# A change to a kernel

A Trainium2 kernel in raw Bass. Each change is traced through the code before it is run; then its result is given, and at the end why.

## The kernel

This version passes the check below. Parts that the changes do not touch are left out, as marked.

~~~python
import math
from collections import namedtuple
from contextlib import ExitStack
import numpy as np
import concourse.bass as bass
from concourse import mybir
F32 = mybir.dt.float32
F32R = mybir.dt.float32r
I32 = mybir.dt.int32
U8 = mybir.dt.uint8
ACT = mybir.ActivationFunctionType
ALU = mybir.AluOpType
P = 128
# ... lines 14 to 16 left out
ROUND = 1.5 * 2.0**23
TWO_PI = 2.0 * math.pi
PI_A = 6.28125
PI_B = float(np.float32(np.round((TWO_PI - PI_A) * 2**20) / 2**20))
PI_C = TWO_PI - PI_A - PI_B
DMA = 16
def at_least(eng, sem, count):
    if isinstance(count, int) and count <= 0:
        return
    eng.wait_ge(sem, count)
def variance(dve, st, part, mean, ve, stats_ok, done, var_ready, n, rows):
    even, odd, half = st[:, :, 0:3], st[:, :, 3:6], rows // 2
    at_least(dve, *stats_ok)
    dve.tensor_tensor(part[:, 0, :], even[:, :, 1], odd[:, :, 1], ALU.subtract)
    dve.tensor_tensor(part[:, 1, :], even[:, :, 2], odd[:, :, 2], ALU.add)
    dve.tensor_tensor(part[:, 2, :], even[:, :, 1], odd[:, :, 1], ALU.add).then_inc(done, 1)
    at_least(dve, done, n * 3 + 1)
    dve.tensor_tensor(part[:, 3, :], part[:, 0, :], part[:, 0, :], ALU.mult)
    dve.tensor_scalar(mean, part[:, 2, :], 0.5, None, ALU.mult).then_inc(done, 1)
    at_least(dve, done, n * 3 + 2)
    dve.scalar_tensor_tensor(out=part[:, 0, :], in0=part[:, 3, :], scalar=half / 2.0, in1=part[:, 1, :],
# ... lines 38 to 127 stand in the diff
            def then(ins):
# ... lines 129 to 135 stand in the diff
            then(dve.tensor_tensor(col[:, 2:3], col[:, 1:2], q_hi[:, :].bitcast(F32), ALU.subtract))
            then(dve.scalar_tensor_tensor(out=col[:, 3:4], in0=q_hi[:, :].bitcast(F32), scalar=-NUM_STEPS,
                                          in1=col[:, 0:1], op0=ALU.mult, op1=ALU.add))
            then(dve.scalar_tensor_tensor(out=col[:, 4:5], in0=col[:, 2:3], scalar=-NUM_STEPS,
                                          in1=col[:, 3:4], op0=ALU.mult, op1=ALU.add))
            then(dve.scalar_tensor_tensor(out=col[:, 5:6], in0=col[:, 4:5], scalar=1.0 / NUM_STEPS,
# ... lines 142 to 183 stand in the diff
    HG = P // HD
    G = H // HG
    PAIRS, SLOTS = B // 2, 2 * G
    wq, wk, wv, wo = w
# ... lines 188 to 200 stand in the diff
        v = sb("v", [P, 2, 2, DM])
        bias = sb("bias", [P, 2, H, S])
        mask = sb("mask", [P, 2, S], U8)
# ... lines 204 to 207 left out
        pT = sb("pT", [P, 2, HG, P])
        cT = [sb(f"cT_{n}", [P, G, P], F32R) for n in ("hi", "lo")]
# ... lines 210 to 229 stand in the diff
        qk_done, score_ready, max_done, nmax_ready, exp_done = sem("qk_done"), sem("score_ready"), sem("max_done"), sem("nmax_ready"), sem("exp_done")
        rinv_ready, prob_ready = sem("rinv_ready"), sem("prob_ready")
# ... lines 232 to 248 stand in the diff
        def _(sp):
            def load_bias(q, b):
                at_least(sp, score_ready, (q - 1) * SLOTS + (G * b + G))
                for half in (slice(0, H // 2), slice(H // 2, H)):
                    sp.dma_start(bias[:, b, half, :], bias_rows[:, bass.ds(q * 2 + b, 1), half, :]).then_inc(bias_in[b], DMA)
                sp.dma_start(mask[:, b, :], mask_rows[:, bass.ds(q * 2 + b, 1), :]).then_inc(mask_in[b], DMA)
            def spread_k(q, b):
                at_least(sp, k_split, q * G + G)
                at_least(sp, qk_done, (q - 1) * SLOTS + (G * b + G))
                for j in range(HG):
                    rows = slice(HD * j, HD * j + HD)
                    sp.dma_start(kbd[b][rows, :, :, j, :].bitcast(F32), kT[rows, :, :, b * P:(b + 1) * P].bitcast(F32)).then_inc(kbd_in[b], DMA)
            def store(q, b):
                at_least(sp, r_ready, q * 2 + (b + 1))
                sp.dma_start(r_rows[:, bass.ds(q * 2 + b, 1), :], rout[:, b, :]).then_inc(r_out[b], DMA)
            def step(p, u, on):
                if on.attn:
# ... lines 266 to 273 stand in the diff
                                 .to_broadcast([P, 2, 2 * DM])).then_inc(adab_in, DMA)
                if on.prev:
                    store(p - 1, 0)
                if on.proj:
                    load_bias(p + 1, 0)
                    spread_k(p + 1, 0)
                if on.prev:
                    store(p - 1, 1)
# ... lines 282 to 285 left out
        def _(pool):
            def add_mask(q, b, g):
                at_least(pool, bias_in[b], (q + 1) * (2 * DMA))
                at_least(pool, neg_ready[b], q + 1)
                heads = slice(HG * g, HG * g + HG)
                pool.tensor_tensor(bias[:, b, heads, :], bias[:, b, heads, :],
                                   mneg[:, b, :].unsqueeze(1).to_broadcast([P, HG, S]), ALU.add).then_inc(bias_ready[b], 1)
            def normalize_p(t, i):
                at_least(pool, rinv_ready, t + 1)
# ... lines 295 to 305 stand in the diff
                for n in range(SLOTS):
                    b, g = n // G, n % G
                    if on.attn and n or on.prev and n == 0:
                        normalize_p(p * SLOTS + n - 1, (g - 1) % 2)
                    if g == 0 and on.attn:
                        add_mask(p, b, G - 1)
                    if g and b == 0 and on.attn:
                        add_mask(p, 1, g - 1)
                    if g and b == 1 and on.proj:
                        add_mask(p + 1, 0, g - 1)
# ... lines 316 to 336 stand in the diff
                act.activation(kf[:, g % 2, :], psD[g % 2][:, 0:2 * P], ACT.Identity,
                               bias=bk_c[:, g:g + 1]).then_inc(k_copied, 1)
            def copy_q(q, g):
                at_least(act, q_done, q * G + (g + 1))
                at_least(act, q_split, q * G + (g - 1))
                act.activation(qf[:, g % 2, :], psD[(g + 1) % 2 if g < 2 else 1][:, 0:2 * P], ACT.Identity,
                               bias=bq_s[:, g:g + 1], scale=HD ** -0.5).then_inc(q_copied, 1)
            def copy_pT(t, i):
                at_least(act, pt_done, t + 1)
                at_least(act, pv_done, t - 1)
                act.activation(pT[:, i, :, :], psP[i][:, :, :], ACT.Copy).then_inc(pt_copied, 1)
            def exps(t, g):
                at_least(act, nmax_ready, t + 1)
                for j in range(HG):
                    last = act.activation(s[:, g % 2, j, :], s[:, g % 2, j, :], ACT.Exp,
                                          bias=nmx[:, g % 2, j:j + 1], accum_out=sums[:, g % 2, j:j + 1])
                last.then_inc(exp_done, 1)
            def step(p, u, on):
                for n in range(SLOTS):
                    b, g = n // G, n % G
# ... lines 357 to 364 stand in the diff
                        copy_q(p + 1, 2 * n - 10)
                    if on.attn:
                        exps(t, g)
                    if on.proj and n in (2, 3):
                        copy_k(p + 1, 2 * n - 3)
                    if on.proj and n in (5, 7):
                        copy_q(p + 1, n - 4)
# ... lines 372 to 394 stand in the diff
                dve.tensor_tensor(v[:, u, b, :], psD[1 - b][:, :], bv_bc[:, :], ALU.add).then_inc(v_ready, 1)
            def scores(p, t, b, g):
# ... lines 397 to 399 left out
                dve.tensor_tensor(s[:, g % 2, :, :], psS[g % 2][:, :, :], bias[:, b, HG * g:HG * g + HG, :],
                                  ALU.add).then_inc(score_ready, 1)
# ... lines 402 to 404 left out
                dve.tensor_scalar(nmx[:, g % 2, :], mx[:, g % 2, :], -1.0, None, ALU.mult).then_inc(nmax_ready, 1)
# ... lines 406 to 409 left out
            def negate_mask(q, b):
                at_least(dve, mask_in[b], (q + 1) * DMA)
                at_least(dve, bias_ready[b], q * G)
                dve.tensor_scalar(mneg[:, b, :], mask[:, b, :], LOWEST, None, ALU.mult).then_inc(neg_ready[b], 1)
# ... lines 414 to 438 stand in the diff
                    t = p * SLOTS + n
                    if on.attn and n or on.prev and n == 0:
                        invert(t - 1, (g - 1) % 2)
                    if n == 0 and on.attn:
                        split_q(p, 3)
                    if n == 1 and on.prev:
                        add_residual(p - 1, 1 - u, 0)
                    if n == 2 and on.proj:
                        add_bv(p + 1, 1 - u, 0)
                    if n == 5 and on.prev:
                        add_residual(p - 1, 1 - u, 1)
                    if on.attn:
                        scores(p, t, b, g)
                    if n == 0 and on.attn:
# ... lines 453 to 460 stand in the diff
                        context(p, 0)
                    if on.proj:
                        for gg in {3: (0, 1), 4: (2, 3)}.get(n, ()):
                            split_k(p + 1, gg)
# ... lines 465 to 477 stand in the diff
            def three(out, stat, moving, start, stop):
                (sh, sl), (mh, ml) = stat, moving
# ... lines 480 to 490 stand in the diff
                    at_least(pe, kbd_in[b], (p + 1) * (HG * DMA))
                if b == 0:
                    at_least(pe, q_split, p * G + (g + 1))
                at = slice(b * P, (b + 1) * P)
                three(psS[g % 2][:, :, :], [x[:, g, at] for x in qT], [kbd[b][:, i, g, :, :] for i in range(2)],
                      True, True).then_inc(qk_done, 1)
            def transpose_p(t, i):
                at_least(pe, prob_ready, t + 1)
                at_least(pe, pt_copied, t - 1)
                for j in range(HG):
                    last = pe.transpose(psP[i][:, j, :], s[:, i, j, :], ident[:, :])
                last.then_inc(pt_done, 1)
            def pv(q, t, u, b, g):
# ... lines 504 to 507 left out
                for j in range(HG):
                    h = HG * g + j
                    last = pe.matmul(psC[HD * j:HD * j + HD, g, :], v[:, u, b, h * HD:(h + 1) * HD],
                                     pT[:, g % 2, j, :], start=True, stop=True, tile_position=(0, HD * j))
# ... lines 512 to 518 stand in the diff
                                 c == 0, c == CH - 1)
                if chunks[-1] == CH - 1:
# ... lines 521 to 527 stand in the diff
                last.then_inc(done, 1)
            def project_o(q, b):
                at_least(pe, ctx_split, q * 2 + (b + 1))
                for c in range(CH):
                    last = three(psD[0][:, :], [x[:, c, :] for x in cT], [m[:, c, :] for m in wo], c == 0, c == CH - 1)
                last.then_inc(o_done, 1)
# ... lines 534 to 551 stand in the diff
                if n == 2 and on.proj:
                    if on.prev:
# ... lines 554 to 578 left out
                if n == 6 and on.proj:
                    at_least(pe, q_copied, q * G + 1)
                    project_t(q, 2, wq, 1, q_done)
                    at_least(pe, q_copied, q * G + 2)
                    project_v(q, 1, range(CH // 2))
                if n == 7 and on.proj:
# ... lines 585 to 590 stand in the diff
                    t = p * SLOTS + n
                    if on.attn:
                        qk(p, t, b, g)
                    dense(p, n, on)
                    if on.attn and n or on.prev and n == 0:
                        transpose_p(t - 1, (g - 1) % 2)
                    if n == 1 and on.prev:
                        for g in (G - 2, G - 1):
                            pv(p - 1, t - 1 - G + g, 1 - u, 1, g)
                    if n in (3, 5, 7) and on.attn:
                        for m in (n - 3, n - 2):
                            pv(p, p * SLOTS + m, u, m // G, m % G)
            run(pe, step)
def feed_block(nc, d, resid, ident, out):
    B, S, DM = d["x"].shape
    FF = d["W1"].shape[1]
    CH, J = DM // P, FF // P
    NB = 4
    GROUPS, ROWS = B // NB, NB * P
    with ExitStack() as ctx:
        sb = lambda name, shape, dt=F32: ctx.enter_context(nc.sbuf_tensor(name, shape, dt))
        sem = lambda name: ctx.enter_context(nc.semaphore(name))
        w1 = [sb(f"w1_{n}", [P, CH, FF], F32R) for n in ("hi", "lo")]
        w2 = [sb(f"w2_{n}", [P, J, DM], F32R) for n in ("hi", "lo")]
# ... lines 615 to 617 left out
        st, part, mean, ve, rstd, expo = (sb("st2", [P, NB, 6]), sb("part2", [P, 4, NB]), sb("mean2", [P, NB]), sb("ve2", [P, NB]),
# ... lines 619 to 621 left out
        hT = [sb(f"hT_{n}", [P, CH, ROWS], F32R) for n in ("hi", "lo")]
        gf = sb("gf", [P, 2, ROWS])
        gT = [sb(f"gT_{n}", [P, 2, ROWS], F32R) for n in ("hi", "lo")]
        psH = [ctx.enter_context(nc.psum_tensor(f"psH{i}", [P, ROWS], F32)) for i in range(2)]
        psY = [ctx.enter_context(nc.psum_tensor(f"psY{i}", [P, DM], F32)) for i in range(NB)]
        psX = [ctx.enter_context(nc.psum_tensor(f"psX2{i}", [P, CH, P], F32)) for i in range(2)]
        cols_in, rows_in, r_in, y_out = sem("cols_in"), sem("rows_in"), [sem(f"r_in{i}") for i in range(2)], [sem(f"y_out{i}") for i in range(2)]
        w_in = [sem(f"raw_in{i}") for i in range(2)]
        w_hi, w_ready = sem("w_hi"), sem("w_ready")
        expo_ok, bn_done, part_done, var_ready, rstd_ready, hn_ready, b2_added = (
            sem("expo_ok2"), sem("bn_done2"), sem("part_done2"), sem("var_ready2"), sem("rstd_ready2"), sem("hn_ready"), sem("b2_added"))
        xt_done, xt_copied, h_hi, h_split = sem("xt_done2"), sem("xt_copied2"), sem("h_hi"), sem("h_split")
# ... lines 634 to 725 left out
            def statistics(n, u, k):
                at_least(dve, r_in[u], (done_before(n, u) + 1) * DMA)
                dve.bn_stats(st[:, k, :], r[:, u, k, :]).then_inc(bn_done, 1)
# ... lines 729 to 789 left out
        def _(pe):
# ... lines 791 to 795 left out
            def transpose_h(n, b):
# ... lines 797 to 800 left out
                last.then_inc(xt_done, 1)
            def up(n, j, first):
# ... lines 803 to 810 left out
                last.then_inc(up_done, 1)
            def down(n, j):
                at_least(pe, g_split, n * J + (j + 1))
                for b in range(NB):
                    if j == 0:
                        at_least(pe, y_ready, (n - 1) * NB + (b + 1))
                    last = three(psY[b][:, :], [x[:, j % 2, b * P:(b + 1) * P] for x in gT],
                                 [m[:, j, :] for m in w2], j == 0, j == J - 1)
                last.then_inc(down_done, 1)
# ... lines 820 to 830 left out
def layer(nc, d, out):
    B, S, DM = d["x"].shape
    CH, H = DM // P, d["bias"].shape[1]
    assert S == P and DM == 4 * P and H == 16 and B % 4 == 0
    resid = nc.dram_tensor("resid", [B, S, DM], F32, kind="Internal").ap()
    ada_rows = nc.dram_tensor("ada_rows", [B, 2 * DM], F32, kind="Internal").ap()
    with ExitStack() as whole:
        ident = whole.enter_context(nc.sbuf_tensor("ident", [P, P], F32))
# ... lines 839 to 849 stand in the diff
                                "W1", "b1", "W2", "b2", "g2", "beta2")}
def kernel(**inputs):
# ... lines 852 to 858 left out
    half = arrays["in_x"].shape[2] // 2
# ... lines 860 to 866 left out
~~~

## The check

Each version is built for the chip and then run in the instruction-level simulator with its race detector on. The run must end, and the outputs must be finite and agree with the reference within bounds. A version can fail by a data race, a semaphore race, a deadlock, NaN or inf, wrong values, a read of memory that it has not written, or a refusal by the build. The simulator fills memory that was never written with NaN and refuses most reads of bytes that still belong to an earlier tile.

## Change 1, to the kernel above

~~~diff
--- before.py
+++ after.py
@@ -38,90 +38,168 @@
                              op0=ALU.mult, op1=ALU.add).then_inc(done, 1)
     at_least(dve, done, n * 3 + 3)
     dve.tensor_scalar(ve, part[:, 0, :], 1.0 / rows, EPS, ALU.mult, ALU.add).then_inc(var_ready, 1)
-def setup_block(nc, d, w, adaT, ada_rows, ident, bq_s, bk_c, bv_bc, kbd):
+def split(dve, hi, lo, of, hi_sem, done, n):
+    dve.tensor_copy(hi, of).then_inc(hi_sem, 1)
+    at_least(dve, hi_sem, n + 1)
+    dve.tensor_tensor(lo, of, hi.bitcast(F32), ALU.subtract).then_inc(done, 1)
+class FirstNorm:
+    def __init__(self, nc, ctx, x, ident, psX):
+        sb = lambda name, shape, dt=F32: ctx.enter_context(nc.sbuf_tensor(name, shape, dt))
+        sem = lambda name: ctx.enter_context(nc.semaphore(name))
+        B, _, DM = x.shape
+        self.DM, self.CH, self.ident, self.psX = DM, DM // P, ident, psX
+        self.rows = x.rearrange("b s n -> s b n")
+        self.xin, self.xn = sb("xin", [P, 2, DM]), sb("xn", [P, 2, DM])
+        self.st, self.part = sb("st", [P, 2, 6]), sb("part", [P, 4, 2])
+        self.mean, self.ve, self.rstd, self.expo = sb("mean", [P, 2]), sb("ve", [P, 2]), sb("rstd", [P, 2]), sb("expo", [P, 2])
+        self.adaT = sb("adaT", [P, 2 * self.CH, B])
+        self.xTf = sb("xTf", [P, self.CH, P])
+        self.xT = [sb(f"xT_{n}", [P, self.CH, 2 * P], F32R) for n in ("hi", "lo")]
+        self.x_in, self.bn_done, self.part_done, self.var_ready, self.rstd_ready, self.xn_ready = (
+            sem("x_in"), sem("bn_done"), sem("part_done"), sem("var_ready"), sem("rstd_ready"), sem("xn_ready"))
+        self.xt_done, self.xt_copied, self.x_hi, self.x_split = sem("xt_done"), sem("xt_copied"), sem("x_hi"), sem("x_split")
+        self.res_ready, self.q_done = sem("res_ready"), sem("q_done")
+    def load(self, sp, q):
+        at_least(sp, self.xn_ready, q * 2)
+        sp.dma_start(self.xin[:, :, :], self.rows[:, bass.ds(q * 2, 2), :]).then_inc(self.x_in, DMA)
+    def statistics(self, dve, q):
+        at_least(dve, self.x_in, (q + 1) * DMA)
+        at_least(dve, self.xn_ready, q * 2)
+        for b in range(2):
+            dve.bn_stats(self.st[:, b, :], self.xin[:, b, :]).then_inc(self.bn_done, 1)
+        at_least(dve, self.rstd_ready, q)
+        variance(dve, self.st, self.part, self.mean[:, :], self.ve[:, :], (self.bn_done, q * 2 + 2),
+                 self.part_done, self.var_ready, q, self.DM)
+    def root(self, pool, q):
+        at_least(pool, self.var_ready, q + 1)
+        pool.tensor_tensor(self.rstd[:, :], self.ve[:, :], self.expo[:, :], ALU.pow).then_inc(self.rstd_ready, 1)
+    def normalize(self, dve, q, b):
+        at_least(dve, self.rstd_ready, q + 1)
+        at_least(dve, self.xt_done, q * 2)
+        at_least(dve, self.res_ready, q * 2)
+        dve.tensor_scalar(self.xn[:, b, :], self.xin[:, b, :], self.mean[:, b:b + 1], self.rstd[:, b:b + 1],
+                          ALU.subtract, ALU.mult).then_inc(self.xn_ready, 1)
+    def transpose(self, pe, q, b):
+        at_least(pe, self.xn_ready, q * 2 + (b + 1))
+        at_least(pe, self.xt_copied, q * 2 + b)
+        for c in range(self.CH):
+            last = pe.transpose(self.psX[:, c, :], self.xn[:, b, c * P:(c + 1) * P], self.ident[:, :])
+        last.then_inc(self.xt_done, 1)
+    def copy(self, act, q, b):
+        at_least(act, self.xt_done, q * 2 + (b + 1))
+        at_least(act, self.x_split, q * 2 + b)
+        at = bass.ds(q * 2 + b, 1)
+        for c in range(self.CH):
+            last = act.activation(self.xTf[:, c, :], self.psX[:, c, :], ACT.Identity,
+                                  scale=self.adaT[:, c, at], bias=self.adaT[:, self.CH + c, at])
+        last.then_inc(self.xt_copied, 1)
+    def split(self, dve, q, b):
+        at_least(dve, self.xt_copied, q * 2 + (b + 1))
+        at_least(dve, self.q_done, q * 4)
+        at = slice(b * P, (b + 1) * P)
+        split(dve, self.xT[0][:, :, at], self.xT[1][:, :, at], self.xTf[:, :, :], self.x_hi, self.x_split, q * 2 + b)
+def setup_block(nc, d, w, norm, ada_rows, bq_s, bk_c, bv_bc, kbd, raw_o, wo_in):
     B, DM = d["x"].shape[0], d["x"].shape[2]
     HALF, CH, HD = DM // 2, DM // P, DM // 16
+    assert 2 * B == P
+    ident = norm.ident
     with ExitStack() as ctx:
         sb = lambda name, shape, dt=F32: ctx.enter_context(nc.sbuf_tensor(name, shape, dt))
         sem = lambda name: ctx.enter_context(nc.semaphore(name))
-        raw = [sb(f"raw_{n}", [P, CH, DM]) for n in ("q", "k", "v", "o")]
+        names = "vkq"
+        raw = [sb(f"raw_{n}", [P, CH, DM]) for n in names]
+        split_w = [w["qkvo".index(n)] for n in names]
         w_ada = sb("w_ada", [P, CH, 2 * DM])
-        b_ada = sb("b_ada", [B, 2 * DM])
+        b_ada = sb("b_ada", [P, 2 * CH])
         bo_bc = sb("bo_bc", [B, DM])
         bq_raw = sb("bq_raw", [P, CH])
-        t_int = sb("t_int", [B, 1], I32)
-        col = sb("col", [B, 8])
-        q_hi = sb("q_hi", [B, 1], F32R)
-        freqs = sb("freqs", [B, HALF])
-        angle = sb("angle", [B, HALF])
-        turns = sb("turns", [B, 2, HALF])
-        rest = sb("rest", [B, 2, HALF])
-        emb = sb("emb", [B, DM])
-        expm = sb("expm", [B, DM])
-        gate = sb("gate", [B, DM])
-        embT = sb("embT", [P, CH, B])
-        ada = sb("ada", [B, 2 * DM])
+        t_int = sb("t_int", [P, 1], I32)
+        col = sb("col", [P, 8])
+        quarter = sb("quarter", [P, 2])
+        q_hi = sb("q_hi", [P, 1], F32R)
+        freqs, angle, turns, rest = (sb(n, [P, HALF]) for n in ("freqs", "angle", "turns", "rest"))
+        emb, expm, gate = (sb(n, [P, HALF]) for n in ("emb", "expm", "gate"))
+        embT = sb("embT", [P, 2, CH // 2, B])
         rows = sb("rows", [B, 2 * DM])
-        psT = ctx.enter_context(nc.psum_tensor("psT", [P, 2 * CH, B], F32))
-        psA = ctx.enter_context(nc.psum_tensor("psA", [B, 2, DM], F32))
-        small_in, ada_in, bias_in, w_in = sem("small_in"), sem("ada_in"), sem("row_bias_in"), [sem(f"w_in{i}") for i in range(4)]
-        zeroed, ident_ok, step, sin_ok, exp_ok = sem("zeroed"), sem("ident_ok"), sem("step"), sem("sin_ok"), sem("exp_ok")
-        turned, embT_ok, ada_ok, adaT_ok, rows_out, hi_ok = (
-            sem("turned"), sem("embT_ok"), sem("ada_ok"), sem("adaT_ok"), sem("rows_out"), sem("hi_ok"))
-        rest_ok, ada_sum, chain = sem("rest_ok"), sem("ada_sum"), sem("chain")
+        psT = ctx.enter_context(nc.psum_tensor("psT", [P, CH // 2, 2 * B], F32))
+        psA = ctx.enter_context(nc.psum_tensor("psA", [P, 2 * CH, B], F32))
+        psR = ctx.enter_context(nc.psum_tensor("psR", [B, 2, DM], F32))
+        small_in, ada_in, bias_in, w_in = sem("small_in"), sem("ada_in"), sem("row_bias_in"), [sem(f"w_in{i}") for i in range(3)]
+        zeroed, ident_ok, gate_ok, sin_ok, exp_ok = sem("zeroed"), sem("ident_ok"), sem("gate_ok"), sem("sin_ok"), sem("exp_ok")
+        quarter_ok, rest_ok, chain, gate_turned, embT_ok, ada_done, ada_ok, rows_turned, rows_ok, rows_out, w_hi = (
+            sem("quarter_ok"), sem("rest_ok"), sem("chain"), sem("gate_turned"), sem("embT_ok"), sem("ada_done"),
+            sem("ada_ok"), sem("rows_turned"), sem("rows_ok"), sem("rows_out"), sem("w_hi"))
         block = ctx.enter_context(nc.Block())
         @block.sync
         def _(sp):
-            sp.dma_start(t_int[:, :], d["t"].rearrange("(b a) -> b a", a=1)).then_inc(small_in, DMA)
-            sp.dma_start(freqs[:, :], d["freqs"].rearrange("(a f) -> a f", a=1).to_broadcast([B, HALF])).then_inc(small_in, DMA)
+            for half in (slice(0, B), slice(B, 2 * B)):
+                sp.dma_start(t_int[half, :], d["t"].rearrange("(b a) -> b a", a=1)).then_inc(small_in, DMA)
+            sp.dma_start(freqs[:, :], d["freqs"].rearrange("(a f) -> a f", a=1).to_broadcast([P, HALF])).then_inc(small_in, DMA)
+            norm.load(sp, 0)
             sp.dma_start(w_ada[:, :, :], d["W_ada"].rearrange("(c p) n -> p c n", p=P)).then_inc(ada_in, DMA)
-            sp.dma_start(b_ada[:, :], d["b_ada"].rearrange("(a f) -> a f", a=1).to_broadcast([B, 2 * DM])).then_inc(bias_in, DMA)
-            sp.dma_start(bo_bc[:, :], d["bo"].rearrange("(a f) -> a f", a=1).to_broadcast([B, DM])).then_inc(bias_in, DMA)
-            sp.dma_start(bv_bc[:, :], d["bv"].rearrange("(a f) -> a f", a=1).to_broadcast([P, DM])).then_inc(bias_in, DMA)
-            with nc.allow_non_contiguous_dma(reason="bias columns of 512 floats"):
-                sp.dma_start(bq_raw[:, :], d["bq"].rearrange("(c p) -> p c", p=P)).then_inc(bias_in, DMA)
-                sp.dma_start(bk_c[:, :], d["bk"].rearrange("(c p) -> p c", p=P)).then_inc(bias_in, DMA)
-            for i, name in enumerate(("Wq", "Wk", "Wv", "Wo")):
-                sp.dma_start(raw[i][:, :, :], d[name].rearrange("(c p) n -> p c n", p=P)).then_inc(w_in[i], DMA)
-            sp.wait_ge(ada_sum, 3)
+            with nc.allow_non_contiguous_dma(reason="bias columns"):
+                for t, name in ((b_ada, "b_ada"), (bq_raw, "bq"), (bk_c, "bk")):
+                    sp.dma_start(t[:, :], d[name].rearrange("(c p) -> p c", p=P)).then_inc(bias_in, DMA)
+            for i, n in enumerate(names):
+                sp.dma_start(raw[i][:, :, :], d["W" + n].rearrange("(c p) n -> p c n", p=P)).then_inc(w_in[i], DMA)
+                if i == 0:
+                    sp.dma_start(bo_bc[:, :], d["bo"].rearrange("(a f) -> a f", a=1).to_broadcast([B, DM])).then_inc(bias_in, DMA)
+                    sp.dma_start(bv_bc[:, :], d["bv"].rearrange("(a f) -> a f", a=1).to_broadcast([P, DM])).then_inc(bias_in, DMA)
+            sp.dma_start(raw_o[:, :, :], d["Wo"].rearrange("(c p) n -> p c n", p=P)).then_inc(wo_in, DMA)
+            sp.wait_ge(rows_ok, 2)
             sp.dma_start(ada_rows, rows[:, :]).then_inc(rows_out, DMA)
             sp.wait_ge(rows_out, DMA)
         @block.gpsimd
         def _(pool):
+            for a in range(2):
+                for c, unit in enumerate((1.0, TWO_PI)):
+                    pool.memset(quarter[a * B:(a + 1) * B, c:c + 1], 0.25 * unit * a).then_inc(quarter_ok, 1)
+            pool.wait_ge(quarter_ok, 4)
+            pool.memset(norm.expo[:, :], -0.5).then_inc(quarter_ok, 1)
             pool.memset(ident[:, :], 0.0).then_inc(ident_ok, 1)
             pool.wait_ge(ident_ok, 1)
             pool.affine_select(out=ident[:, :], in_=ident[:, :], compare_op=ALU.not_equal, fill=1.0,
                                base=0, pattern=[[-1, P]], channel_multiplier=1).then_inc(ident_ok, 1)
+            pool.wait_ge(quarter_ok, 5)
+            norm.root(pool, 0)
             for t in kbd:
                 pool.memset(t[:, :, :, :, :].bitcast(F32), 0.0).then_inc(zeroed, 1)
             pool.wait_ge(zeroed, len(kbd))
         @block.scalar
         def _(act):
+            def high(i):
+                act.wait_ge(w_in[i], DMA)
+                act.activation(split_w[i][0][:, :, :], raw[i][:, :, :], ACT.Copy).then_inc(w_hi, 1)
             act.wait_ge(rest_ok, 1)
-            act.activation(emb[:, :], rest[:, :, :].rearrange("b a f -> b (a f)"), ACT.Sin).then_inc(sin_ok, 1)
+            act.activation(emb[:, :], rest[:, :], ACT.Sin).then_inc(sin_ok, 1)
             act.wait_ge(sin_ok, 1)
             act.activation(expm[:, :], emb[:, :], ACT.Exp, scale=-1.0).then_inc(exp_ok, 1)
-            for i in range(4):
-                act.wait_ge(w_in[i], DMA)
-                act.activation(w[i][0][:, :, :], raw[i][:, :, :], ACT.Copy).then_inc(hi_ok, 1)
+            high(0)
+            act.wait_ge(ada_ok, 2)
+            norm.copy(act, 0, 0)
+            high(1)
+            norm.copy(act, 0, 1)
+            high(2)
         @block.tensor
         def _(pe):
             pe.wait_ge(ident_ok, 2)
-            pe.wait_ge(step, 1)
-            for c in range(CH):
-                last = pe.transpose(psT[:, c, :], gate[:, c * P:(c + 1) * P], ident[0:B, 0:B])
-            last.then_inc(turned, 1)
+            pe.wait_ge(gate_ok, 1)
+            for c in range(CH // 2):
+                last = pe.transpose(psT[:, c, :], gate[:, c * P:(c + 1) * P], ident[:, :])
+            last.then_inc(gate_turned, 1)
+            norm.transpose(pe, 0, 0)
             pe.wait_ge(embT_ok, 1)
             pe.wait_ge(ada_in, DMA)
-            for h in range(2):
+            for n in range(2 * CH):
                 for c in range(CH):
-                    last = pe.matmul(psA[:, h, :], embT[:, c, :], w_ada[:, c, h * DM:(h + 1) * DM],
+                    last = pe.matmul(psA[:, n, :], w_ada[:, c, n * P:(n + 1) * P], embT[:, c // 2, c % 2, :],
                                      start=(c == 0), stop=(c == CH - 1))
-            last.then_inc(ada_ok, 1)
-            pe.wait_ge(ada_sum, 2)
-            for c in range(2 * CH):
-                last = pe.transpose(psT[:, c, :], ada[:, c * P:(c + 1) * P], ident[0:B, 0:B])
-            last.then_inc(turned, 1)
+            last.then_inc(ada_done, 1)
+            pe.wait_ge(ada_ok, 2)
+            for n in range(2 * CH):
+                last = pe.transpose(psR[:, n // CH, n % CH * P:(n % CH + 1) * P], norm.adaT[:, n, :], ident[:, :])
+            last.then_inc(rows_turned, 1)
+            norm.transpose(pe, 0, 1)
         @block.vector
         def _(dve):
             count = [0]
@@ -129,7 +207,10 @@
                 count[0] += 1
                 ins.then_inc(chain, 1)
                 dve.wait_ge(chain, count[0])
-            dve.wait_ge(small_in, 2 * DMA)
+            def low(i):
+                dve.wait_ge(w_hi, i + 1)
+                dve.tensor_tensor(split_w[i][1][:, :, :], raw[i][:, :, :], split_w[i][0][:, :, :].bitcast(F32), ALU.subtract)
+            dve.wait_ge(small_in, 3 * DMA)
             then(dve.tensor_copy(col[:, 0:1], t_int[:, :]))
             then(dve.tensor_scalar(col[:, 1:2], col[:, 0:1], 1.0 / NUM_STEPS, None, ALU.mult))
             then(dve.tensor_copy(q_hi[:, :], col[:, 1:2]))
@@ -142,42 +223,46 @@
                                           in1=col[:, 1:2], op0=ALU.mult, op1=ALU.add))
             then(dve.tensor_scalar(col[:, 6:7], col[:, 5:6], RESCALE, None, ALU.mult))
             then(dve.tensor_scalar(angle[:, :], freqs[:, :], col[:, 6:7], None, ALU.mult))
-            for a, quarter in enumerate((0.0, 0.25)):
-                k, r = turns[:, a, :], rest[:, a, :]
-                then(dve.tensor_scalar(k, angle[:, :], 1.0 / TWO_PI, quarter, ALU.mult, ALU.add))
-                then(dve.tensor_scalar(k, k, ROUND, None, ALU.add))
-                then(dve.tensor_scalar(k, k, ROUND, None, ALU.subtract))
-                then(dve.scalar_tensor_tensor(out=r, in0=k, scalar=-PI_A, in1=angle[:, :], op0=ALU.mult, op1=ALU.add))
-                then(dve.scalar_tensor_tensor(out=r, in0=k, scalar=-PI_B, in1=r, op0=ALU.mult, op1=ALU.add))
-                then(dve.scalar_tensor_tensor(out=r, in0=k, scalar=-PI_C, in1=r, op0=ALU.mult, op1=ALU.add))
-                if quarter:
-                    then(dve.tensor_scalar(r, r, TWO_PI * quarter, None, ALU.add))
-            dve.tensor_scalar(rest[:, :, :], rest[:, :, :], 3.1415925, -3.1415925, ALU.min, ALU.max).then_inc(rest_ok, 1)
+            k, r = turns[:, :], rest[:, :]
+            dve.wait_ge(quarter_ok, 5)
+            then(dve.tensor_scalar(k, angle[:, :], 1.0 / TWO_PI, quarter[:, 0:1], ALU.mult, ALU.add))
+            then(dve.tensor_scalar(k, k, ROUND, None, ALU.add))
+            then(dve.tensor_scalar(k, k, ROUND, None, ALU.subtract))
+            then(dve.scalar_tensor_tensor(out=r, in0=k, scalar=-PI_A, in1=angle[:, :], op0=ALU.mult, op1=ALU.add))
+            then(dve.scalar_tensor_tensor(out=r, in0=k, scalar=-PI_B, in1=r, op0=ALU.mult, op1=ALU.add))
+            then(dve.scalar_tensor_tensor(out=r, in0=k, scalar=-PI_C, in1=r, op0=ALU.mult, op1=ALU.add))
+            then(dve.tensor_scalar(r, r, quarter[:, 1:2], None, ALU.add))
+            dve.tensor_scalar(r, r, 3.1415925, -3.1415925, ALU.min, ALU.max).then_inc(rest_ok, 1)
+            norm.statistics(dve, 0)
             dve.wait_ge(exp_ok, 1)
             then(dve.tensor_scalar(expm[:, :], expm[:, :], 1.0, None, ALU.add))
             then(dve.reciprocal(expm[:, :], expm[:, :]))
-            dve.tensor_tensor(gate[:, :], emb[:, :], expm[:, :], ALU.mult).then_inc(step, 1)
+            dve.tensor_tensor(gate[:, :], emb[:, :], expm[:, :], ALU.mult).then_inc(gate_ok, 1)
+            for b in range(2):
+                norm.normalize(dve, 0, b)
+            dve.wait_ge(gate_turned, 1)
+            dve.tensor_copy(embT[:, :, :, :], psT[:, :, :].rearrange("p c (a b) -> p a c b", a=2)).then_inc(embT_ok, 1)
+            low(0)
             dve.wait_ge(bias_in, 5 * DMA)
             dve.tensor_scalar(bq_s[:, :], bq_raw[:, :], HD ** -0.5, None, ALU.mult)
-            dve.wait_ge(turned, 1)
-            dve.tensor_copy(embT[:, :, :], psT[:, 0:CH, :]).then_inc(embT_ok, 1)
-            dve.wait_ge(ada_ok, 1)
-            dve.scalar_tensor_tensor(out=ada[:, 0:DM], in0=psA[:, 0, :], scalar=1.0, in1=b_ada[:, 0:DM],
-                                     op0=ALU.add, op1=ALU.add).then_inc(ada_sum, 1)
-            dve.tensor_tensor(ada[:, DM:], psA[:, 1, :], b_ada[:, DM:], ALU.add).then_inc(ada_sum, 1)
-            dve.wait_ge(ada_sum, 2)
-            then(dve.tensor_copy(rows[:, 0:DM], ada[:, 0:DM]))
-            dve.tensor_tensor(rows[:, DM:], ada[:, DM:], bo_bc[:, :], ALU.add).then_inc(ada_sum, 1)
-            dve.wait_ge(turned, 2)
-            dve.tensor_copy(adaT[:, :, :], psT[:, :, :]).then_inc(adaT_ok, 1)
-            for i in range(4):
-                dve.wait_ge(hi_ok, i + 1)
-                dve.tensor_tensor(w[i][1][:, :, :], raw[i][:, :, :], w[i][0][:, :, :].bitcast(F32), ALU.subtract)
-Stages = namedtuple("Stages", "attn prev proj norm")
+            dve.wait_ge(ada_done, 1)
+            column = lambda half: b_ada[:, half].unsqueeze(2).to_broadcast([P, CH, B])
+            scale, shift = slice(0, CH), slice(CH, 2 * CH)
+            dve.scalar_tensor_tensor(out=norm.adaT[:, scale, :], in0=psA[:, scale, :], scalar=1.0, in1=column(scale),
+                                     op0=ALU.add, op1=ALU.add).then_inc(ada_ok, 1)
+            dve.tensor_tensor(norm.adaT[:, shift, :], psA[:, shift, :], column(shift), ALU.add).then_inc(ada_ok, 1)
+            dve.wait_ge(rows_turned, 1)
+            dve.tensor_copy(rows[:, 0:DM], psR[:, 0, :]).then_inc(rows_ok, 1)
+            dve.tensor_tensor(rows[:, DM:], psR[:, 1, :], bo_bc[:, :], ALU.add).then_inc(rows_ok, 1)
+            norm.split(dve, 0, 0)
+            low(1)
+            norm.split(dve, 0, 1)
+            low(2)
+Stages = namedtuple("Stages", "attn prev proj turn norm start")
 def stages(p, pairs):
     there = lambda q: 0 <= q < pairs
-    return Stages(there(p), there(p - 1), there(p + 1), there(p + 2))
-def attention_block(nc, d, w, adaT, ada_rows, resid, ident, bq_s, bk_c, bv_bc, kbd):
+    return Stages(there(p), there(p - 1), there(p + 1), p >= 0 and there(p + 1), there(p + 2), p == -1)
+def attention_block(nc, d, w, norm, ada_rows, resid, psD, bq_s, bk_c, bv_bc, kbd, raw_o, wo_in):
     B, S, DM = d["x"].shape
     H = d["bias"].shape[1]
     HD, CH = DM // H, DM // P
@@ -188,13 +273,8 @@
     with ExitStack() as ctx:
         sb = lambda name, shape, dt=F32: ctx.enter_context(nc.sbuf_tensor(name, shape, dt))
         sem = lambda name: ctx.enter_context(nc.semaphore(name))
-        xin = sb("xin", [P, 2, DM])
-        xn = sb("xn", [P, 2, DM])
         xres = sb("xres", [P, 2, 2, DM])
-        st, part, mean, ve, rstd, expo = sb("st", [P, 2, 6]), sb("part", [P, 4, 2]), sb("mean", [P, 2]), sb("ve", [P, 2]), sb("rstd", [P, 2]), sb("expo", [P, 2])
         adab = sb("adab", [P, 2, 2 * DM])
-        xTf = sb("xTf", [P, CH, P])
-        xT = [sb(f"xT_{n}", [P, CH, 2 * P], F32R) for n in ("hi", "lo")]
         kf, qf = sb("kf", [P, 2, 2 * P]), sb("qf", [P, 2, 2 * P])
         qT = [sb(f"qT_{n}", [P, G, 2 * P], F32R) for n in ("hi", "lo")]
         kT = sb("kT", [P, 2, G, 2 * P], F32R)
@@ -210,20 +290,16 @@
         rout = sb("rout", [P, 2, DM])
         psS = [ctx.enter_context(nc.psum_tensor(f"psS{i}", [P, HG, S], F32)) for i in range(2)]
         psP = [ctx.enter_context(nc.psum_tensor(f"psP{i}", [P, HG, P], F32)) for i in range(2)]
-        psD = [ctx.enter_context(nc.psum_tensor(f"psD{i}", [P, DM], F32)) for i in range(2)]
         psC = ctx.enter_context(nc.psum_tensor("psC", [P, G, P], F32))
-        psX = ctx.enter_context(nc.psum_tensor("psX", [P, CH, P], F32))
-        x_in, adab_in = sem("x_in"), sem("adab_in")
+        adab_in = sem("adab_in")
         bias_in = [sem(f"bias_in{b}") for b in range(2)]
         kbd_in = [sem(f"kbd_in{b}") for b in range(2)]
         r_out = [sem(f"r_out{b}") for b in range(2)]
-        expo_ok, bn_done, part_done, var_ready, rstd_ready, xn_ready = (
-            sem("expo_ok"), sem("bn_done"), sem("part_done"), sem("var_ready"), sem("rstd_ready"), sem("xn_ready"))
-        xt_done, xt_copied, x_hi, x_split = sem("xt_done"), sem("xt_copied"), sem("x_hi"), sem("x_split")
-        res_half, res_ready = sem("res_half"), sem("res_ready")
+        res_half, wo_hi, wo_split = sem("res_half"), sem("wo_hi"), sem("wo_split")
         v_done, v_ready = sem("v_done"), sem("v_ready")
         k_done, k_copied, k_hi, k_split = sem("k_done"), sem("k_copied"), sem("k_hi"), sem("k_split")
-        q_done, q_copied, q_hi, q_split = sem("q_done"), sem("q_copied"), sem("q_hi"), sem("q_split")
+        q_copied, q_hi, q_split = sem("q_copied"), sem("q_hi"), sem("q_split")
+        q_done, res_ready, xT, ident = norm.q_done, norm.res_ready, norm.xT, norm.ident
         mask_in = [sem(f"mask_in{b}") for b in range(2)]
         neg_ready = [sem(f"neg_ready{b}") for b in range(2)]
         bias_ready = [sem(f"bias_ready{b}") for b in range(2)]
@@ -232,17 +308,16 @@
         pt_done, pt_copied, pv_done = sem("pt_done"), sem("pt_copied"), sem("pv_done")
         ctx_hi, ctx_split, o_done, r_ready = sem("ctx_hi"), sem("ctx_split"), sem("o_done"), sem("r_ready")
         block = ctx.enter_context(nc.Block())
-        x_rows = d["x"].rearrange("b s n -> s b n")
         bias_rows = d["bias"].rearrange("b h q k -> q b h k")
         mask_rows = d["mask"].rearrange("b a q k -> q b (a k)")
         r_rows = resid.rearrange("b s n -> s b n")
         def run(eng, step):
             first, last = 2, PAIRS - 3
-            for p in range(-2, first):
+            for p in range(-1, first):
                 step(p, p % 2, stages(p, PAIRS))
             with eng.Fori(0, (last - first + 1) // 2) as i:
                 for u in range(2):
-                    step(i * 2 + (first + u), u, Stages(True, True, True, True))
+                    step(i * 2 + (first + u), u, Stages(True, True, True, True, True, False))
             for p in range(last + 1, PAIRS + 1):
                 step(p, p % 2, stages(p, PAIRS))
         @block.sync
@@ -266,8 +341,7 @@
                     load_bias(p, 1)
                     spread_k(p, 1)
                 if on.norm:
-                    at_least(sp, xn_ready, p * 2 + 4)
-                    sp.dma_start(xin[:, :, :], x_rows[:, bass.ds(p * 2 + 4, 2), :]).then_inc(x_in, DMA)
+                    norm.load(sp, p + 2)
                 if on.proj:
                     at_least(sp, res_ready, p * 2 + 2)
                     sp.dma_start(adab[:, :, :], ada_rows[bass.ds(p * 2 + 2, 2), :].unsqueeze(0)
@@ -295,11 +369,11 @@
                 pool.tensor_tensor(s[:, i, :, :], s[:, i, :, :], rinv[:, i, :].unsqueeze(2).to_broadcast([P, HG, S]),
                                    ALU.mult).then_inc(prob_ready, 1)
             def residual(q, u, b, prev):
-                at_least(pool, xn_ready, q * 2 + (b + 1))
+                at_least(pool, norm.xn_ready, q * 2 + (b + 1))
                 at_least(pool, adab_in, (q + 1) * DMA)
                 if prev:
                     at_least(pool, r_ready, (q - 2) * 2 + (b + 1))
-                pool.tensor_tensor(xres[:, u, b, :], xn[:, b, :], adab[:, b, 0:DM], ALU.mult).then_inc(res_half, 1)
+                pool.tensor_tensor(xres[:, u, b, :], norm.xn[:, b, :], adab[:, b, 0:DM], ALU.mult).then_inc(res_half, 1)
                 at_least(pool, res_half, q * 2 + (b + 1))
                 pool.tensor_tensor(xres[:, u, b, :], xres[:, u, b, :], adab[:, b, DM:], ALU.add).then_inc(res_ready, 1)
             def step(p, u, on):
@@ -316,21 +390,10 @@
                     if n in (3, 5) and on.proj:
                         residual(p + 1, 1 - u, n // 4, on.prev)
                     if n == 6 and on.norm:
-                        at_least(pool, var_ready, p + 3)
-                        pool.tensor_tensor(rstd[:, :], ve[:, :], expo[:, :], ALU.pow).then_inc(rstd_ready, 1)
-            pool.memset(expo[:, :], -0.5).then_inc(expo_ok, 1)
-            pool.wait_ge(expo_ok, 1)
+                        norm.root(pool, p + 2)
             run(pool, step)
         @block.scalar
         def _(act):
-            def copy_xT(q, b):
-                at_least(act, xt_done, q * 2 + (b + 1))
-                at_least(act, x_split, q * 2 + b)
-                at = bass.ds(q * 2 + b, 1)
-                for c in range(CH):
-                    last = act.activation(xTf[:, c, :], psX[:, c, :], ACT.Identity,
-                                          scale=adaT[:, c, at], bias=adaT[:, CH + c, at])
-                last.then_inc(xt_copied, 1)
             def copy_k(q, g):
                 at_least(act, k_done, q * G + (g + 1))
                 at_least(act, k_split, q * G + (g - 1))
@@ -357,8 +420,11 @@
                     t = p * SLOTS + n
                     if n < 2 and on.prev or n >= 2 and on.attn:
                         copy_pT(t - 2, g % 2)
-                    if on.proj and n < 2:
-                        copy_xT(p + 1, n)
+                    if on.turn and n < 2:
+                        norm.copy(act, p + 1, n)
+                    if on.start and n == 4:
+                        act.wait_ge(wo_in, DMA)
+                        act.activation(wo[0][:, :, :], raw_o[:, :, :], ACT.Copy).then_inc(wo_hi, 1)
                     if on.proj and n in (2, 3):
                         copy_k(p + 1, 2 * n - 4)
                     if on.proj and n in (5, 6):
@@ -372,23 +438,14 @@
             run(act, step)
         @block.vector
         def _(dve):
-            def split(hi, lo, of, hi_sem, done, n):
-                dve.tensor_copy(hi, of).then_inc(hi_sem, 1)
-                at_least(dve, hi_sem, n + 1)
-                dve.tensor_tensor(lo, of, hi.bitcast(F32), ALU.subtract).then_inc(done, 1)
-            def split_x(q, b):
-                at_least(dve, xt_copied, q * 2 + (b + 1))
-                at_least(dve, q_done, q * G)
-                at = slice(b * P, (b + 1) * P)
-                split(xT[0][:, :, at], xT[1][:, :, at], xTf[:, :, :], x_hi, x_split, q * 2 + b)
             def split_k(q, g):
                 at_least(dve, k_copied, q * G + (g + 1))
                 at_least(dve, kbd_in[1], q * (HG * DMA))
-                split(kT[:, 0, g, :], kT[:, 1, g, :], kf[:, g % 2, :], k_hi, k_split, q * G + g)
+                split(dve, kT[:, 0, g, :], kT[:, 1, g, :], kf[:, g % 2, :], k_hi, k_split, q * G + g)
             def split_q(q, g):
                 at_least(dve, q_copied, q * G + (g + 1))
                 at_least(dve, qk_done, (q - 1) * SLOTS + (G + g + 1))
-                split(qT[0][:, g, :], qT[1][:, g, :], qf[:, g % 2, :], q_hi, q_split, q * G + g)
+                split(dve, qT[0][:, g, :], qT[1][:, g, :], qf[:, g % 2, :], q_hi, q_split, q * G + g)
             def add_bv(q, u, b):
                 at_least(dve, v_done, q * 2 + (b + 1))
                 at_least(dve, pv_done, (q - 2) * SLOTS + (G * b + G))
@@ -414,25 +471,12 @@
             def context(q, b):
                 at_least(dve, pv_done, q * SLOTS + (G * b + G))
                 at_least(dve, o_done, q * 2 + b)
-                split(cT[0][:, :, :], cT[1][:, :, :], psC[:, :, :], ctx_hi, ctx_split, q * 2 + b)
+                split(dve, cT[0][:, :, :], cT[1][:, :, :], psC[:, :, :], ctx_hi, ctx_split, q * 2 + b)
             def add_residual(q, u, b):
                 at_least(dve, o_done, q * 2 + (b + 1))
                 at_least(dve, res_ready, q * 2 + (b + 1))
                 at_least(dve, r_out[b], q * DMA)
                 dve.tensor_tensor(rout[:, b, :], psD[0][:, :], xres[:, u, b, :], ALU.add).then_inc(r_ready, 1)
-            def statistics(q):
-                at_least(dve, x_in, (q + 1) * DMA)
-                at_least(dve, xn_ready, q * 2)
-                for b in range(2):
-                    dve.bn_stats(st[:, b, :], xin[:, b, :]).then_inc(bn_done, 1)
-                at_least(dve, rstd_ready, q)
-                variance(dve, st, part, mean[:, :], ve[:, :], (bn_done, q * 2 + 2), part_done, var_ready, q, DM)
-            def normalize(q, b):
-                at_least(dve, rstd_ready, q + 1)
-                at_least(dve, xt_done, q * 2)
-                at_least(dve, res_ready, q * 2)
-                dve.tensor_scalar(xn[:, b, :], xin[:, b, :], mean[:, b:b + 1], rstd[:, b:b + 1],
-                                  ALU.subtract, ALU.mult).then_inc(xn_ready, 1)
             def step(p, u, on):
                 for n in range(SLOTS):
                     b, g = n // G, n % G
@@ -453,8 +497,12 @@
                         negate_mask(p, 1)
                     if n == 4 and on.proj:
                         negate_mask(p + 1, 0)
-                    if n < 2 and on.proj:
-                        split_x(p + 1, n)
+                    if n < 2 and on.turn:
+                        norm.split(dve, p + 1, n)
+                    if n == 4 and on.start:
+                        dve.wait_ge(wo_hi, 1)
+                        dve.tensor_tensor(wo[1][:, :, :], raw_o[:, :, :], wo[0][:, :, :].bitcast(F32),
+                                          ALU.subtract).then_inc(wo_split, 1)
                     if n == 2 and on.prev:
                         context(p - 1, 1)
                     if n == 6 and on.attn:
@@ -465,13 +513,13 @@
                         for gg in {5: (0,), 6: (1,), 7: (2,)}.get(n, ()):
                             split_q(p + 1, gg)
                     if n == 5 and on.norm:
-                        statistics(p + 2)
+                        norm.statistics(dve, p + 2)
                     if n == 7 and on.norm:
-                        normalize(p + 2, 0)
+                        norm.normalize(dve, p + 2, 0)
                     if n == 7 and on.proj:
                         add_bv(p + 1, 1 - u, 1)
                     if n == 7 and on.norm:
-                        normalize(p + 2, 1)
+                        norm.normalize(dve, p + 2, 1)
             run(dve, step)
         @block.tensor
         def _(pe):
@@ -480,11 +528,6 @@
                 pe.matmul(out, sh, mh, start=start, stop=False)
                 pe.matmul(out, sh, ml, start=False, stop=False)
                 return pe.matmul(out, sl, mh, start=False, stop=stop)
-            def transpose_x(q, b):
-                at_least(pe, xn_ready, q * 2 + (b + 1))
-                for c in range(CH):
-                    last = pe.transpose(psX[:, c, :], xn[:, b, c * P:(c + 1) * P], ident[:, :])
-                last.then_inc(xt_done, 1)
             def qk(p, t, b, g):
                 at_least(pe, score_ready, t - 1)
                 if g == 0:
@@ -512,7 +555,7 @@
                 last.then_inc(pv_done, 1)
             def project_v(q, b, chunks):
                 if chunks[0] == 0:
-                    at_least(pe, x_split, q * 2 + (b + 1))
+                    at_least(pe, norm.x_split, q * 2 + (b + 1))
                 at = slice(b * P, (b + 1) * P)
                 for c in chunks:
                     last = three(psD[1 - b][:, :], [x[:, c, at] for x in xT], [m[:, c, :] for m in wv],
@@ -521,7 +564,7 @@
                     last.then_inc(v_done, 1)
             def project_t(q, g, wm, bank, done):
                 if g == 0:
-                    at_least(pe, x_split, q * 2 + 2)
+                    at_least(pe, norm.x_split, q * 2 + 2)
                 for c in range(CH):
                     last = three(psD[bank][:, 0:2 * P], [m[:, c, g * P:(g + 1) * P] for m in wm],
                                  [x[:, c, :] for x in xT], c == 0, c == CH - 1)
@@ -534,18 +577,16 @@
             def dense(p, n, on):
                 q = p + 1
                 if n == 0:
-                    if on.proj:
-                        at_least(pe, xt_copied, q * 2)
-                        transpose_x(q, 0)
+                    if on.turn:
+                        norm.transpose(pe, q, 0)
                     if on.prev:
                         if on.attn:
                             at_least(pe, v_ready, p * 2 + 2)
                         else:
                             at_least(pe, r_ready, p * 2 - 2)
                         project_o(p - 1, 0)
-                    if on.proj:
-                        at_least(pe, xt_copied, q * 2 + 1)
-                        transpose_x(q, 1)
+                    if on.turn:
+                        norm.transpose(pe, q, 1)
                 if n == 1 and on.proj:
                     at_least(pe, q_copied, p * G + G)
                     project_v(q, 0, range(CH))
@@ -585,6 +626,8 @@
                     project_v(q, 1, range(CH // 2, CH))
                     at_least(pe, q_copied, q * G + 3)
                     project_t(q, 3, wq, 1, q_done)
+                    if on.start:
+                        pe.wait_ge(wo_split, 1)
             def step(p, u, on):
                 for n in range(SLOTS):
                     b, g = n // G, n % G
@@ -839,11 +882,14 @@
         with ExitStack() as ctx:
             sb = lambda name, shape, dt=F32: ctx.enter_context(nc.sbuf_tensor(name, shape, dt))
             w = [[sb(f"w{n}_{part}", [P, CH, DM], F32R) for part in ("hi", "lo")] for n in "qkvo"]
-            adaT = sb("adaT", [P, 2 * CH, B])
             bq_s, bk_c, bv_bc = sb("bq_s", [P, CH]), sb("bk_c", [P, CH]), sb("bv_bc", [P, DM])
             kbd = [sb(f"kbd{b}", [P, 2, H // 4, 4, P], F32R) for b in range(2)]
-            setup_block(nc, d, w, adaT, ada_rows, ident, bq_s, bk_c, bv_bc, kbd)
-            attention_block(nc, d, w, adaT, ada_rows, resid, ident, bq_s, bk_c, bv_bc, kbd)
+            raw_o, wo_in = sb("raw_o", [P, CH, DM]), ctx.enter_context(nc.semaphore("wo_in"))
+            psX = ctx.enter_context(nc.psum_tensor("psX", [P, CH, P], F32))
+            psD = [ctx.enter_context(nc.psum_tensor(f"psD{i}", [P, DM], F32)) for i in range(2)]
+            norm = FirstNorm(nc, ctx, d["x"], ident, psX)
+            setup_block(nc, d, w, norm, ada_rows, bq_s, bk_c, bv_bc, kbd, raw_o, wo_in)
+            attention_block(nc, d, w, norm, ada_rows, resid, psD, bq_s, bk_c, bv_bc, kbd, raw_o, wo_in)
         feed_block(nc, d, resid, ident, out)
 _INS = {"x": "x", "t": "itok_B_34_63", "bias": "fside_Bx16xSxS_0", "mask": "mask_Bx1xSxS_bk0"} | {
     n: f"L0_cond_{n}" for n in ("W_ada", "b_ada", "Wq", "bq", "Wk", "bk", "Wv", "bv", "Wo", "bo",
~~~

### Trace

1. Hunks in order.
- `split` becomes a module function. `FirstNorm` takes over load, statistics, root, normalize, transpose, copy and split, with xin, xn, st, adaT, xTf, xT and their semaphores, `res_ready` and `q_done` included.
- `setup_block`: raw drops to three weights in order "vkq". The embedding lies on 128 partitions as (a b). PSUM is psT, psA, psR. The SP, Pool, ACT, PE and DVE streams are rewritten, with pair 0 normalized and transposed here.
- `Stages` gains `turn` and `start`. `run` begins at p=-1.
- Wo is split at p=-1, n=4, with `wo_hi` and `wo_split`.
- `layer` allocates raw_o, wo_in, psX, psD and norm.

2. Space. `assert 2 * B == P` fixes B=64 (the input shape is not printed, so B=64 is taken). PSUM in setup: psX 1, psD 2, psT 1 KiB, psA 8·64·4 = 2 KiB, psR 4 KiB, at most 7 banks. In attention: psX, psD, psS, psP, psC = 1+2+2+2+1 = 8. Even if psT were not padded to a bank, every 256 B or 512 B matmul output would stay within one bank.

3. SBUF in attention, bytes. Persistent: ident 512, w 65536, bq/bk 32, bv 2048, kbd 32768, raw_o 8192, norm 20592, sum 129680. Local: xres, adab, qT, kT, v are 5·8192; bias 16384; kf/qf, pT, cT, rout are 4·4096; mask 256; sum 73984. The omitted lines hold s, mneg and small columns; their uses suggest about 5248. Total 208912 against about 208 KiB (which the Trainium skill gives under SBUF size). Setup: 129680 plus about 54 KiB, lower. It fits, with about 4 KB to spare.

4. SP in setup. `small_in` gets two t halves and freqs, 48, and DVE waits `3 * DMA`. `bias_in` gets b_ada, bq, bk, bo, bv, 80, against `5 * DMA`. Both are full totals, so partial completions cannot satisfy them. b_ada is 1024 = 8·128, matching [P, 2*CH]. `split_w` maps v→2, k→1, q→0, matching "W"+n.

5. Pool. Four memsets on quarter give `quarter_ok` 4, expo gives 5. DVE waits 5 before reading quarter, whose rows 64..127 hold 0.25 and 0.25·2π. `root` reads ve after `var_ready` 1 and expo after 5. Could Pool block DVE? DVE needs only quarter_ok 5 before `norm.statistics(dve, 0)`, and that is issued before root. No cycle.

6. Values of the embedding. Partition a·64+b holds sin for a=0, cos for a=1; adding 0 for a=0 keeps the old result. Operands: `tensor_scalar` with one immediate and one [P,1] fp32 pointer is legal. Transpose gives psT[p, c', a·64+b]; the copy `"p c (a b) -> p a c b"` puts it in embT[p,a,c',b]. Feature index is a·256 + c'·128 + p, chunk 2a+c', and the matmul reads `embT[:, c // 2, c % 2, :]` against w_ada chunk c. The chunks agree.

7. psA groups: for each n, four matmuls with start at c=0, then the next n. All in one bank perhaps, but each group closes before the next `first_mm` clears bits, and later clearing leaves data. Output [128,64] = W slice transposed times embᵀ, which is adaT's layout. DVE adds 1 and b_ada to the scale half, b_ada to the shift half; one PSUM input each. PE and ACT wait `ada_ok` 2.

8. psR: transposing adaT[:, n, :] (128×64) gives 64×128 at `n % CH * P`, meaning (n%4)·128. rows takes psR 0, then psR 1 plus bo_bc, as before. SP waits `rows_ok` 2, stores, and waits `rows_out`, so ada_rows is landed before attention reads it.

9. Setup deadlock trace.
- DVE: statistics(0), exp_ok, gate, normalize(0,0), (0,1), gate_turned, embT, low(0), ada_done, rows_turned, split(0,0), low(1), split(0,1), low(2).
- PE: gate transposes, transpose(0,0) at xn_ready 1, embT_ok, psA, ada_ok 2, psR, transpose(0,1) at xt_copied 1.
- ACT: sin, exp, high(0), copy(0,0) at ada_ok 2, high(1), copy(0,1) at xt_done 2 and x_split 1, high(2).
low(0) needs w_hi 1, issued before ACT's ada_ok wait. split(0,0) needs only copy(0,0). low(1) needs high(1), whose own wait is only `w_in[1]`; it stands behind ACT's ada_ok wait, and DVE issues both ada_ok increments before low(1). Everything advances.

10. Bank overlap between engines in setup: psX is rewritten for b=1 only after `xt_copied` 1. DVE reads psT after `gate_turned`, psA after `ada_done`, psR after `rows_turned`; PE writes those regions on the other side of each wait. xTf is rewritten by copy(0,1) after `x_split` 1.

11. Same-engine hazards on DVE. In `variance` each dependent op waits on `done`. gate reads expm after the chain wait and emb through sin_ok and exp_ok. normalize reads mean after rstd_ready, which follows var_ready, issued after done 3. embT's reader is PE, gated. low(i) waits w_hi; its output carries no increment, and its readers are in the next block. The Trainium skill does not say what a block's end orders; `bq_s` and the removed low halves relied on that same boundary, so this form is accepted by a version that ran clean.

12. Attention at p=-1: attn and prev False, proj True, turn False, norm True, start True, u=1. SP `norm.load(sp, 1)` waits xn_ready 2, held from setup, since norm's semaphores live in the outer context. PE project_v(0,0) waits x_split 1. Pool residual(0,0), (0,1) at n=3, 5 need xn_ready 1, 2 and adab_in 16. DVE statistics(1) waits x_in 32; normalize(1) waits xt_done 2 (already 2) and res_ready 2. Pool's root(1) at n=6 comes after both residuals, so no cycle. The removed p=-2 step did only pair 0's normalization, now in setup.

13. At p=0, turn is True: transpose(1,0) waits xt_copied 2, copy(1,0) waits xt_done 3 and x_split 2, split waits q_done 4. A middle trip q: 2q, 2q+1, 4q, the same thresholds as the removed functions. At p=PAIRS-1 proj and turn are both False. In `Fori`, six Stages fields are given.

14. Wo. Could raw_o be read before landing, its DMA outliving setup? ACT `act.wait_ge(wo_in, DMA)` precedes the read, raw_o is outer storage. DVE waits wo_hi 1, subtracts, increments wo_split; PE waits it at n=7 of p=-1. First project_o is at p=1. ACT reaches n=4 after copy_k, needing k_split 2 from DVE n=3, earlier than DVE's wo_hi wait. Closed.

15. Names. Inside method `split`, the call resolves to the module function. xT, ident, q_done, res_ready are rebound locally. Semaphore "wo_hi" shares a string with tensor "wo_hi"; nothing printed shows a shared namespace, so this remains a small build risk.

16. Weighing: no fault followed. The riskiest new access is raw_o and wo crossing blocks, closed by `act.wait_ge(wo_in, DMA)` and `pe.wait_ge(wo_split, 1)`; SBUF margin and the name are residual risks. The forecast is that the version passes.

Verdict before the run: it passes the check (chance of passing: 85 in 100).

### Result

The version passed the check.

## Why change 1 passed

A near version failed with a data race:

~~~text
RaceCondition: Serialization hazard (Pool instruction with Q7 core 0 writing SBUF partitions 64-79 then Pool instruction with Q7 core 4 writing SBUF partitions 64-79): the earlier instruction is Pool instruction #8 and engine Pool is only synchronized with Pool instructions through #4 when the current instruction issues; two Q7 cores both reading, or both writing, the same 16 SBUF partitions at the same time can corrupt data and hang the Pool engine (seen on trn2 hardware). Make the Pool engine wait for the earlier instruction's completion before it issues the current one.
Earlier instruction:
[cut]
~~~

From that version to this one:

~~~diff
--- before.py
+++ after.py
@@ -155,4 +155,5 @@
                 for c, unit in enumerate((1.0, TWO_PI)):
                     pool.memset(quarter[a * B:(a + 1) * B, c:c + 1], 0.25 * unit * a).then_inc(quarter_ok, 1)
+            pool.wait_ge(quarter_ok, 4)
             pool.memset(norm.expo[:, :], -0.5).then_inc(quarter_ok, 1)
             pool.memset(ident[:, :], 0.0).then_inc(ident_ok, 1)
~~~

The easiest place to break is Pool's new prologue in `setup_block`. `assert 2 * B == P` makes B 64, so the two `quarter` memsets for a = 1 start at partition 64. By the settled Q7 map, counted from the operand's start partition, core 0 writes partitions 64 to 79 there. The next memset, on `norm.expo[:, :]`, starts at partition 0, so core 4 writes partitions 64 to 79. The bytes differ, but two cores would be writing the same 16 partitions.

The line `pool.wait_ge(quarter_ok, 4)` keeps this right. Each of the four memsets increments `quarter_ok` once and nothing else has incremented it by then, so 4 means all four are complete before `expo`, and before the later `ident` memset, is issued.

The near version differs only by lacking that line. Its message names core 0 then core 4, both writing partitions 64-79. The pair is likely an a = 1 `quarter` memset and the `expo` memset, since the message's ids are not tied to source lines. The deciding rule, that two cores must not both read or both write the same 16 partitions at once, comes from the message. The Trainium skill's GPSIMD reference adds that consecutive Pool instructions are not a barrier between Q7 cores.

On a chip. No chip run of this version is shown, and a pass in the simulator leaves that open.

The trace in hindsight. The forecast was right, but no step met the riskiest place. Step 5 counted "Four memsets on quarter give `quarter_ok` 4, expo gives 5" and asked only about DVE's reads, `root` and a cycle. It never quoted Pool's own wait for 4 or compared start partitions 64 and 0.

Recounted, the SBUF sum in step 3 is 129680 + 73984 + about 5248 = 208912, which leaves about 3,900 bytes. The 5248 is a guess about left-out lines.

The pass settles that guess as far as fit goes, the shared string "wo_hi" of step 15, and, for the simulator, the block boundary that step 11 relied on for `low(i)` and `bq_s`.

To carry over. When a change adds Pool memsets that start at a partition other than 0, list the Pool instructions next to them with another start partition, map Q7 cores from each start, and check that a wait on completion separates any two that put different cores on the same 16 partitions.
